# A change to a kernel

A Trainium2 kernel in raw Bass. Each change is traced through the code before it is run; then its result is given, and at the end why.

## The inputs

From the reference program:

~~~python
kernel_name = 'mk_gps_d1_gnn_r32_f3b2b7'
~~~

The reference program's inputs, by name, type and shape:

~~~text
x: float32 [3125, 256]
src: int32 [50000]
dst: int32 [50000]
edge_attr_64: float32 [50000, 64]
L0_gnn_W_fc: float32 [256, 256]
L0_gnn_W_e: float32 [64, 256]
L0_gnn_attn_h: float32 [8, 32]
L0_gnn_attn_e: float32 [8, 32]
L0_gnn_attn_t: float32 [8, 32]
L0_gnn_bias: float32 [8, 32]
L0_mix_Wqkv: float32 [768, 256]
L0_mix_bqkv: float32 [768]
L0_mix_Wproj: float32 [256, 256]
L0_mix_bproj: float32 [256]
L0_mix_temperature: float32 [1, 8, 1, 1]
L0_ffn_W_gat: float32 [256, 16]
L0_ffn_att_src: float32 [4, 4]
L0_ffn_att_dst: float32 [4, 4]
L0_ffn_b_gat: float32 [16]
L0_ffn_ln_gamma: float32 [16]
L0_ffn_ln_beta: float32 [16]
L0_ffn_W1: float32 [4, 256, 512]
L0_ffn_b1: float32 [4, 512]
L0_ffn_W2: float32 [4, 512, 256]
L0_ffn_b2: float32 [4, 256]
L0_ffn_edge_index: int32 [2, 32768]
~~~

## The kernel

This version passes the check below. Parts that the changes do not touch are left out, as marked.

~~~python
from contextlib import ExitStack
import concourse.bass as bass
from concourse import mybir
F32 = mybir.dt.float32
BF16 = mybir.dt.bfloat16
I32 = mybir.dt.int32
ALU = mybir.AluOpType
ACT = mybir.ActivationFunctionType
AX_X = mybir.AxisListType.X
RMAX = bass.bass_isa.ReduceOp.max
P = 128
N = 3125
T = (N + P - 1) // P
NT = T * P
C = 256
CB = C // P
H, D = 8, 32
HALF = H // CB
E = 50000
K4 = 4
GE = K4 * P
G1 = (E + GE - 1) // GE
# ... lines 23 to 32 left out
SC = float(D) ** 0.25
# ... lines 34 to 65 left out
def prepare(nc, io, keep, edge, dram):
    with ExitStack() as ctx:
# ... lines 68 to 82 left out
        vare, rstd, half = sb("vare", [P, T]), sb("rstd", [P, T]), sb("half", [P, T])
# ... lines 84 to 87 left out
        dsti, dstf, dstb = sb("dsti", [P, G1, K4], I32), sb("dstf", [P, G1, K4]), sb("dstb", [P, G1, K4])
        red, redall = sb("red", [P, H2X]), sb("redall", [P, H2X])
        rbase, rball = sb("rbase", [P, G1]), sb("rball", [P, G1])
        basef = sb("basef", [P, G1])
        ee = sb("ee", [P, T * PAIRS * 2, H])
        dri, drf, drb = sb("dri", [G1, GE], I32), sb("drf", [G1, GE]), sb("drb", [G1, GE])
        rowbase, relrow = sb("rowbase", [G1, 1]), sb("relrow", [G1, GE], BF16)
# ... lines 95 to 158 left out
        def _(pool):
# ... lines 160 to 171 left out
            for h in range(HALF):
# ... lines 173 to 180 left out
            for h in range(HALF):
# ... lines 182 to 199 left out
        def _(v):
# ... lines 201 to 203 left out
            for n, vec in enumerate((ah, at)):
                step(v.tensor_tensor(prod[:], wf[:, :, 0:C], vec[:].unsqueeze(1).broadcast_to([P, CB, C]), ALU.mult))
                step(v.tensor_reduce(wf[:, :, C + n * H:C + n * H + H],
                                     prod[:].rearrange("p c (h d) -> p c h d", h=H), AX_X, ALU.add))
            step(v.tensor_tensor(prod[:, 0, :], we[:], ae[:], ALU.mult))
            step(v.tensor_reduce(wee[:], prod[:, 0, :].rearrange("p (h d) -> p h d", h=H), AX_X, ALU.add))
# ... lines 210 to 219 left out
            v.tensor_scalar(vare[:], mv[:, :, 1], EPS_LN, None, ALU.add).then_inc(var_made, 1)
            step(v.tensor_copy(dstf[:], dsti[:]))
            step(v.tensor_scalar(dstb[:], dstf[:], 0.0, FAR, ALU.is_lt, ALU.mult))
            step(v.tensor_tensor(dstb[:], dstb[:], dstf[:], ALU.add))
# ... lines 224 to 227 left out
            step(v.tensor_tensor(drb[:], drb[:], drf[:], ALU.add))
# ... lines 229 to 250 left out
            step(v.tensor_tensor(edge.rel[:], dstf[:], basef[:].unsqueeze(2).broadcast_to([P, G1, K4]), ALU.subtract))
# ... lines 252 to 259 left out
            step(v.tensor_tensor(bound[:], redall[:, 0:H], redall[:, H:H2X], ALU.add))
            v.tensor_tensor(arg[:, :, 0, :], ehet[:, :, 0:H], wide(redall[:, 0:H]), ALU.subtract).then_inc(args_made, 1)
            step(v.tensor_tensor(arg[:, :, 1, :], et, wide(bound[:]), ALU.add))
# ... lines 263 to 306 left out
        def _(act):
# ... lines 308 to 334 left out
            act.activation(edge.e12[:, :, 0:H], ee[:, 0:G1 * K4, :], ACT.Exp).then_inc(e_ready, 1)
            act.activation(edge.e12[:, :, H:H2X], ee[:, 0:G1 * K4, :], ACT.Exp, scale=0.2).then_inc(e_ready, 1)
def attend(nc, io, keep, edge, dram):
    with ExitStack() as ctx:
# ... lines 339 to 344 left out
        idx = sb("idx", [P, G1 * K4], I32)
# ... lines 346 to 357 left out
        sq = sb("sq", [P, C])
        ss = [sb(f"ss{b}", [P, H]) for b in range(3)]
        rn = [sb(f"rn{b}", [P, H]) for b in range(3)]
        mhalf, rq = sb("mhalf", [P, H]), sb("rq", [P, H])
        both = sb("both", [P, 3 * C + H * TAIL])
        vt = [both[:, b * C:(b + 1) * C] for b in range(3)]
        tail = both[:, 3 * C:3 * C + H * TAIL].rearrange("p (h d) -> p h d", h=H)
        rec = both[:, 0:2 * C].rearrange("p (c n) -> p c n", c=CB)
        rem = rec
        mixT = both[:, 2 * C:4 * C].rearrange("p (c n) -> p c n", c=CB)
        phi = sb("phi", [P, 16 * H * D])
        kv = sb("kv", [P, CB, 4, P])
        kv16, kvlin, gram = sb("kv16", [P, CB, P]), sb("kvlin", [P, CB, P]), sb("gram", [P, CB, P])
        ksum, vsum = sb("ksum", [P, CB]), sb("vsum", [P, CB])
        farw, s1, s2 = sb("farw", [P, CB, 16]), sb("s1", [P, D]), sb("s2", [P, D])
        qn = sb("qn", [P, C])
        parts = [sb(f"part{n}", [P, CB, 2 * P], BF16) for n in range(3)]
        stack = [sb(f"stack{b}", [3 * D, H, 2 * P], BF16) for b in range(2)]
        qTs = [wqkv[:, :, C:2 * C], wqkv[:, :, 2 * C:3 * C]]
        psE, psP, psG = psum("psE"), psum("psP"), psum("psG")
        psS = [psum(f"psS{b}") for b in range(2)]
        acc = [psum("psKA"), psum("psKB")]
        accT = psum("psKC")
        psQ, psN = acc, accT
        dup = psG[:, 0:H * DUP].rearrange("p (h d) -> p h d", h=H)
        weight = psG[:, H * DUP:H * DUP + K4 * H].rearrange("p (k h) -> p k h", k=K4)
        feat = phi[:].rearrange("p (d h i) -> p h d i", d=16, h=H)
        ring = phi[:].rearrange("p (s j n) -> p s j n", s=8, j=2)
        diag = phi[:, 3584:3584 + P]
        kvt = phi[:, 0:1024].rearrange("p (c f) -> p c f", c=CB)
        twice = phi[:, 1024:1024 + 960].rearrange("p (d i) -> p d i", d=15)
        skew = bass.AP(phi[:].tensor, 1024 + 31, [[16 * H * D, P], [1, D], [63, 15]])
        loaded, filled, b_made, v_step, p_step = (sem("loaded"), sem("filled"), sem("b_made"), sem("v_step"),
                                                  sem("p_step"))
        idx_loaded = sem("idx_loaded")
        rel_loaded = [sem(f"rel_loaded{b}") for b in range(3)]
        etw_loaded = [sem(f"etw_loaded{b}") for b in range(3)]
        got_rows = [sem(f"got_rows{b}") for b in range(3)]
        ohT_made, et_found, et_taken = sem("ohT_made"), sem("et_found"), sem("et_taken")
        msg_made, scattered, added = sem("msg_made"), sem("scattered"), sem("added")
        projected, squared, ss_made, rn_made, rn_used = (sem("projected"), sem("squared"), sem("ss_made"),
                                                         sem("rn_made"), sem("rn_used"))
        phi_made, k_summed = sem("phi_made"), sem("k_summed")
        kv_laid, kv_turned, kv_copied = sem("kv_laid"), sem("kv_turned"), sem("kv_copied")
        qn_made, q_turned, q_copied, split_step, split_made, stacked = (
            sem("qn_made"), sem("q_turned"), sem("q_copied"), sem("split_step"), sem("split_made_q"), sem("stacked"))
        paired, pair_squared, valued = sem("paired"), sem("pair_squared"), sem("valued")
        gram_done, wq_made, norm_summed, mix_made, out_summed, x_added = (
            sem("gram_done"), sem("wq_made"), sem("norm_summed"), sem("mix_made"), sem("out_summed"), sem("x_added"))
# ... lines 407 to 412 stand in the diff
            return P * min(2, T - 2 * b)
        def tiles(b):
            return range(2 * b, min(T, 2 * b + 2))
        STACKS = 16 * 3 * HALF
        def head_of(r):
            return r // 8 * HALF + r % HALF, r % 8 // HALF * 2
        def chunk_of(i):
            return i // STEPS * 5 + i % STEPS // 4
        def slots_at(step):
            return range(step * QG // (NB * STEPS), (step + 1) * QG // (NB * STEPS))
        def slot_of(step):
            return KG + 1 + step * QG // (NB * STEPS)
        @block.sync
        def _(sp):
            sp.dma_start(idx[:], io["src"]).then_inc(idx_loaded, 16)
            def load(g):
                if g >= 3:
                    sp.wait_ge(ohT_made, g - 2)
                sp.dma_start(rel[g % 3][:], dram.rel[g:g + 1, :].broadcast_to([P, GE])).then_inc(rel_loaded[g % 3], 16)
                if g >= 3:
# ... lines 433 to 438 stand in the diff
            sp.dma_start(phi[:, 0:3 * C], io["bqkv"].broadcast_to([P, 3 * C])).then_inc(loaded, 16)
# ... lines 440 to 446 stand in the diff
            pool.wait_ge(p_step, 1)
            pool.wait_ge(idx_loaded, 16)
            def gather(g):
                if g >= 3:
                    pool.wait_ge(msg_made, g - 2)
                for k in range(K4):
                    col = g * K4 + k
                    pool.indirect_dma_start(out=got[g % 3][:, k, :], out_offset=None, in_=dram.table,
                                            in_offset=bass.IndirectOffsetOnAxis(ap=idx[:, col:col + 1], axis=0)
                                            ).then_inc(got_rows[g % 3], 16)
            def inverse_norm(n):
                pool.wait_ge(ss_made, n + 1)
                if n >= 3:
                    pool.wait_ge(rn_used, n - 2)
                pool.tensor_tensor(rn[n % 3][:], ss[n % 3][:], mhalf[:], ALU.pow).then_inc(rn_made, 1)
            norms_after = {0: [0], 1: [1], KG - 1: [T], KG + 1: [T + 1], KG + 3: [T + 2, T + 3]}
# ... lines 463 to 469 stand in the diff
                    inverse_norm(n)
        @block.vector
        def _(v):
            count = [0]
            def step(ins):
                ins.then_inc(v_step, 1)
                count[0] += 1
                return count[0]
            def need(n):
                v.wait_ge(v_step, n)
            def seq(ins):
                need(step(ins))
            def turn(g):
                v.wait_ge(rel_loaded[g % 3], 16 * (g // 3 + 1))
                if g >= 2:
                    v.wait_ge(et_found, g - 1)
                v.tensor_scalar(ohT[g % 2][:], rel[g % 3][:], keep.lane[:], None, ALU.is_equal).then_inc(ohT_made, 1)
            def one_hot(g):
                if g >= 2:
                    v.wait_ge(scattered, g - 1)
                step(v.tensor_tensor(oh[g % 2][:], keep.iota[:].unsqueeze(1).broadcast_to([P, K4, WN]),
                                     edge.rel[:, g, :].unsqueeze(2).broadcast_to([P, K4, WN]), ALU.is_equal))
            def edges(g):
                gb = got[g % 3]
                v.wait_ge(got_rows[g % 3], 16 * K4 * (g // 3 + 1))
                step(v.tensor_tensor(fac[:], gb[:, :, C:TF], edge.e12[:, g * K4:g * K4 + K4, :], ALU.mult))
                v.wait_ge(et_found, g + 1)
                v.tensor_reduce(tb[:], psE[:, 0:K4 * 3 * H2X].rearrange("p (k a r) -> p k r a", k=K4, a=3), AX_X, ALU.add
                                ).then_inc(et_taken, 1)
                if g + 2 < G1:
                    turn(g + 2)
                need(count[0])
                v.wait_ge(et_taken, g + 1)
                s = step(v.tensor_tensor(fac[:], fac[:], tb[:], ALU.mult))
                need(s)
                if g >= 2:
                    v.wait_ge(scattered, g - 1)
                s = step(v.tensor_tensor(msg[g % 2][:, :, C:C + H], fac[:, :, 0:H], fac[:, :, H:H2X], ALU.max))
                by = msg[g % 2][:, :, C:C + H]
                if g < KG:
                    by = weight
                    s = step(v.tensor_tensor(by, fac[:, :, 0:H], fac[:, :, H:H2X], ALU.max))
                need(s)
                v.tensor_tensor(msg[g % 2][:, :, 0:C].rearrange("p k (h d) -> p k h d", d=D),
                                gb[:, :, 0:C].rearrange("p k (h d) -> p k h d", d=D),
                                by.unsqueeze(3).broadcast_to([P, K4, H, D]),
                                ALU.mult).then_inc(msg_made, 1)
                if g >= 1:
                    add_window(g - 1)
                if g + 1 < G1:
                    one_hot(g + 1)
            def add_window(g):
# ... lines 522 to 526 left out
                v.tensor_tensor(to, to, psS[g % 2][:, 0:3 * WN].rearrange("p (c n) -> p c n", c=3), ALU.add
                                ).then_inc(added, 1)
            def sum_squares(n):
                floor = EPS_N ** 2 if n < T else (EPS_N / SC) ** 2
                v.wait_ge(squared, n + 1)
                if n >= 3:
                    v.wait_ge(rn_made, n - 2)
                seq(v.tensor_reduce(ss[n % 3][:], sq[:].rearrange("p (h d) -> p h d", h=H), AX_X, ALU.add))
                v.tensor_scalar(ss[n % 3][:], ss[n % 3][:], floor, None, ALU.max).then_inc(ss_made, 1)
            def features(t):
# ... lines 537 to 547 left out
                window = bass.AP(psG[:].tensor, 0, [[512, P], [DUP, H], [1, 16], [1, D]])
# ... lines 549 to 574 left out
            v.tensor_scalar(temp[:], temp[:], SC, None, ALU.mult).then_inc(b_made, 1)
            sum_squares(0)
            sum_squares(1)
            for t in range(T):
# ... lines 579 to 581 left out
                sum_squares(t + 2)
            v.wait_ge(k_summed, T)
            step(v.memset(diag[:], 0.0))
            def lay(half):
                step(v.tensor_scalar(farw[:, half, :], accT[:, half * TAIL:half * TAIL + 16], 0.5 * SC ** 2, None,
                                     ALU.mult))
                seq(v.tensor_scalar(kvt[:, half, :], acc[half][:], 0.5 * SC ** 2, None, ALU.mult))
# ... lines 589 to 591 left out
                seq(v.tensor_reduce(s1[:], kvt[:, half, D:512].rearrange("p (d i) -> p i d", i=D), AX_X, ALU.add))
                seq(v.tensor_reduce(s2[:], skew, AX_X, ALU.add))
                seq(v.tensor_tensor(s1[:], s1[:], s2[:], ALU.add))
                seq(v.tensor_tensor(s1[:].rearrange("p (a i) -> p a i", a=2), s1[:].rearrange("p (a i) -> p a i", a=2),
                                    farw[:, half, :].unsqueeze(1).broadcast_to([P, 2, 16]), ALU.add))
                v.tensor_tensor(kvt[:, half, 0:D], kvt[:, half, 0:D], s1[:], ALU.subtract).then_inc(kv_laid, 1)
            def copy_back(n, to, col):
                v.wait_ge(kv_turned, n + 1)
                v.tensor_copy(to, psG[:, col * P:col * P + P]).then_inc(kv_copied, 1)
# ... lines 601 to 606 left out
            edges(KG)
# ... lines 608 to 611 left out
            for half in range(CB):
                at = CB * TAIL + half * (D + 1)
                for h in range(HALF):
                    step(v.tensor_scalar(gram[D * h:D * h + D, half, D * h:D * h + D], accT[D * h:D * h + D, at:at + D],
                                         0.5 * SC ** 2 / N, None, ALU.mult))
                step(v.tensor_scalar(ksum[:, half:half + 1], accT[:, at + D:at + D + 1], SC ** 3 / N, None, ALU.mult))
                step(v.tensor_scalar(vsum[:, half:half + 1], accT[:, (half + 1) * TAIL - 1:(half + 1) * TAIL], SC ** 4,
                                     None, ALU.mult))
                for h in range(HALF):
                    hh = HALF * half + h
                    last = v.tensor_copy(diag[D * h:D * h + D, 16 * hh:16 * hh + 16], farw[D * h:D * h + D, half, :])
                last.then_inc(kv_laid, 1)
                copy_back(8 + 2 * half, kv16[:, half, :], 0)
                seq(v.memset(diag[:], 0.0))
                for h in range(HALF):
                    last = v.tensor_scalar(diag[D * h:D * h + D, D * h:D * h + D],
                                           accT[D * h:D * h + D, half * TAIL + 16:half * TAIL + 16 + D],
                                           SC ** 3, None, ALU.mult)
                last.then_inc(kv_laid, 1)
                copy_back(9 + 2 * half, kvlin[:, half, :], 1)
                seq(v.memset(diag[:], 0.0))
            def scaled(t):
                n = T + t
                v.wait_ge(rn_made, n + 1)
                if t >= 1:
                    v.wait_ge(qn_made, t)
                v.tensor_tensor(rq[:], rn[n % 3][:], temp[:], ALU.mult).then_inc(rn_used, 1)
                v.wait_ge(rn_used, n + 1)
                if t >= 1:
                    v.wait_ge(q_turned, t)
                v.tensor_tensor(qn[:].rearrange("p (h d) -> p h d", h=H), raw[n % 3][:].rearrange("p (h d) -> p h d", h=H),
                                rq[:].unsqueeze(2).broadcast_to([P, H, D]), ALU.mult).then_inc(qn_made, 1)
            def split(b):
                w = width(b)
                whole = qTs[b % 2][:, :, 0:w]
                v.wait_ge(q_copied, 2 * b + len(tiles(b)))
                if b >= 1:
                    v.wait_ge(stacked, STACKS * b)
                if b >= 2:
                    v.wait_ge(mix_made, b - 1)
                v.tensor_copy(parts[0][:, :, 0:w], whole).then_inc(split_step, 1)
                v.wait_ge(split_step, 3 * b + 1)
                v.tensor_tensor(rem[:, :, 0:w], whole, parts[0][:, :, 0:w], ALU.subtract).then_inc(split_step, 1)
                v.wait_ge(split_step, 3 * b + 2)
                v.tensor_copy(parts[1][:, :, 0:w], rem[:, :, 0:w]).then_inc(split_step, 1)
                v.wait_ge(split_step, 3 * b + 3)
                v.tensor_tensor(parts[2][:, :, 0:w], rem[:, :, 0:w], parts[1][:, :, 0:w], ALU.subtract
                                ).then_inc(split_made, 1)
            def weigh(b):
                w = width(b)
                v.wait_ge(gram_done, b + 1)
                v.wait_ge(split_made, min(NB, b + 2))
                if b >= 1:
                    v.wait_ge(mix_made, b)
                for half in range(CB):
# ... lines 667 to 678 stand in the diff
                if b >= 1:
                    v.wait_ge(out_summed, b)
                need(inverted[b])
                for half in range(CB):
                    last = v.scalar_tensor_tensor(mixT[:, half, 0:w], psN[:, half * 2 * P:half * 2 * P + w],
                                                  vsum[:, half:half + 1], rec[:, half, 0:w], ALU.add, ALU.mult)
                last.then_inc(mix_made, 1)
            def add_mix(b):
                n = len(tiles(b))
                v.wait_ge(out_summed, b + 1)
                to = keep.x[:, 2 * b:2 * b + n, :]
                v.tensor_tensor(to, to, psG[:, 0:n * C].rearrange("p (t c) -> p t c", t=n), ALU.add).then_inc(x_added, 1)
            inverted = {}
            scaled(0)
            scaled(1)
            sum_squares(T + 2)
# ... lines 695 to 722 stand in the diff
            def square(n):
                act.wait_ge(projected, n + 1)
                if 3 <= n < T + 3:
                    act.wait_ge(rn_used, n - 2)
                if n >= T + 3:
                    act.wait_ge(qn_made, n - T - 2)
                act.copy(raw[n % 3][:], psP[:, 0:C])
                if n < T:
                    if n >= 3:
                        act.wait_ge(k_summed, n - 2)
                    act.mul(vt[n % 3], psP[:, C:2 * C], 1.0 / N)
                if n >= 1:
                    act.wait_ge(ss_made, n)
                act.activation(sq[:], psP[:, 0:C], ACT.Square).then_inc(squared, 1)
            def turned(t):
                b, i = t // 2, t % 2
                act.wait_ge(q_turned, t + 1)
                if b >= 2 and i == 0:
                    act.wait_ge(valued, (b - 2) * 5 + 1)
                    act.wait_ge(wq_made, b - 1)
# ... lines 743 to 757 stand in the diff
                if i >= 8:
                    act.wait_ge(valued, chunk_of(i - 8) + 1)
                pair = psQ[i % 2][:].rearrange("p (j n) -> p j n", j=2)
                n = 2 if r < STEPS - 1 else 1
                act.activation(ring[:, i % 8, 0:n, 0:w], pair[:, 0:n, 0:w], ACT.Square).then_inc(pair_squared, 1)
            for n in range(T + 2):
                square(n)
            turned(0)
# ... lines 766 to 783 stand in the diff
                pe.wait_ge(ohT_made, g + 1)
                pe.wait_ge(etw_loaded[g % 3], 16 * (g // 3 + 1))
                if g >= 1:
                    pe.wait_ge(et_taken, g)
                for k in range(K4):
                    last = pe.matmul(psE[:, k * 3 * H2X:(k + 1) * 3 * H2X], ohT[g % 2][:, k * P:k * P + P], etw[g % 3][:],
                                     start=True, stop=True)
                last.then_inc(et_found, 1)
            def scatter(g):
                pe.wait_ge(msg_made, g + 1)
                if g >= 2:
                    pe.wait_ge(added, g - 1)
                to = psS[g % 2]
                for c in range(CB):
                    for k in range(K4):
                        pe.matmul(to[:, c * WN:c * WN + WN], msg[g % 2][:, k, c * P:c * P + P], oh[g % 2][:, k, :],
                                  start=(k == 0), stop=(k == K4 - 1))
                for k in range(K4):
                    last = pe.matmul(to[32 * k:32 * k + 32, CB * WN:CB * WN + WN], msg[g % 2][:, k, C:MSG],
                                     oh[g % 2][:, k, :], start=True, stop=True)
                last.then_inc(scattered, 1)
            def project(n):
                t = n % T
                lo, hi = (C, 3 * C) if n < T else (0, C)
                if n >= 1:
                    pe.wait_ge(squared, n)
                for c in range(CB):
                    pe.matmul(psP[:, 0:hi - lo], keep.xT[:, c, t * P:t * P + P], wqkv[:, c, lo:hi], start=(c == 0),
                              stop=False)
                pe.matmul(psP[:, 0:hi - lo], selm[:] if t == T - 1 else sel3[:], b3[:, lo:hi], start=False, stop=True
                          ).then_inc(projected, 1)
            def sum_keys(t):
                last_tile = t == T - 1
                pe.wait_ge(phi_made, t + 1)
                for half in range(CB):
                    for h in range(HALF):
                        hh = HALF * half + h
                        rows = slice(D * h, D * h + D)
                        pe.matmul(acc[half][rows, :], vt[t % 3][:, hh * D:hh * D + D],
                                  phi[:].rearrange("p (d h i) -> p h d i", d=16, h=H)[:, hh, :, :],
                                  start=False, stop=last_tile, skip_group_check=True)
                    for h in range(HALF):
                        hh = HALF * half + h
                        rows = slice(D * h, D * h + D)
                        pe.matmul(accT[rows, half * TAIL:(half + 1) * TAIL], vt[t % 3][:, hh * D:hh * D + D],
                                  tail[:, hh, :], start=False, stop=last_tile, skip_group_check=True)
                    for h in range(HALF):
                        hh = HALF * half + h
                        rows = slice(D * h, D * h + D)
                        at = CB * TAIL + half * (D + 1)
# ... lines 834 to 836 left out
            def turn_back(n, block_in, col):
                if n >= 1:
                    pe.wait_ge(kv_copied, n)
                pe.transpose(psG[:, col * P:col * P + P], block_in, keep.ident[:]).then_inc(kv_turned, 1)
            def turn_q(t):
                pe.wait_ge(qn_made, t + 1)
                pe.wait_ge(squared, min(2 * T, T + 2 * (t // 2) + 2))
                if t >= 1:
                    pe.wait_ge(q_copied, t)
                for c in range(CB):
                    last = pe.transpose(psP[:, c * P:c * P + P], qn[:, c * P:c * P + P], keep.ident[:])
                last.then_inc(q_turned, 1)
            def pair(b, r):
                i, w, p = b * STEPS + r, width(b), b % 2
                if r == 0:
                    pe.wait_ge(stacked, STACKS * (b + 1))
# ... lines 853 to 855 left out
                if r < STEPS - 1:
                    h, d0 = head_of(r)
                    for j in range(2):
                        last = pe.matmul(to[:, j * 2 * P:j * 2 * P + w], edge.pairs[0:3 * D, (d0 + j) * P:(d0 + j + 1) * P],
                                         stack[p][:, h, 0:w], start=True, stop=True)
                else:
                    for h in range(H):
                        last = pe.matmul(to[:, 0:w], edge.far[0:3 * D, FAR0 - 16 * h:FAR0 - 16 * h + P], stack[p][:, h, 0:w],
                                         start=(h == 0), stop=(h == H - 1))
                last.then_inc(paired, 1)
            def values(b, q):
                w, p = width(b), b % 2
# ... lines 868 to 874 left out
                if q < 4:
                    i = b * STEPS + 4 * q
                    half, d0 = q // 2, q % 2 * 2
                    pe.wait_ge(pair_squared, i + 4)
                    for j in range(2):
                        for hl in range(HALF):
# ... lines 881 to 883 left out
                else:
                    i = b * STEPS + STEPS - 1
# ... lines 886 to 890 left out
            def grams(b):
                w = width(b)
                if b >= 1:
                    pe.wait_ge(x_added, b)
                for half in range(CB):
                    last = pe.matmul(psG[:, half * 2 * P:half * 2 * P + w], gram[:, half, :], qTs[b % 2][:, half, 0:w],
                                     start=True, stop=True)
                last.then_inc(gram_done, 1)
            def norms(b):
                w = width(b)
                pe.wait_ge(wq_made, b + 1)
                for half in range(CB):
                    last = pe.matmul(psG[:, half * 2 * P:half * 2 * P + w], keep.ones[:], rec[:, half, 0:w],
                                     start=True, stop=True)
                last.then_inc(norm_summed, 1)
            def out(b):
                pe.wait_ge(mix_made, b + 1)
                for i in range(len(tiles(b))):
                    for half in range(CB):
                        last = pe.matmul(psG[:, i * C:i * C + C], mixT[:, half, i * P:i * P + P], wproj[:, half, :],
                                         start=(half == 0), stop=(half == CB - 1))
                last.then_inc(out_summed, 1)
            find(0)
            pe.wait_ge(b_made, 1)
            for bank in (acc[0], acc[1], accT):
                for c in range(2):
                    pe.matmul(bank[:, c * 2 * P:(c + 1) * 2 * P], gram[:, 0, :], gram[:].rearrange("p c n -> p (c n)"),
                              start=True, stop=False, skip_group_check=True)
            project(0)
            project(1)
            for t in range(T):
                find(2 * t + 1)
                scatter(2 * t)
                project(t + 2)
                sum_keys(t)
                find(2 * t + 2)
                scatter(2 * t + 1)
            pe.wait_ge(kv_laid, 1)
            for dg in range(4):
                turn_back(dg, kvt[:, 0, dg * P:dg * P + P], dg % 2)
            pe.wait_ge(kv_laid, 2)
            for dg in range(4):
                turn_back(4 + dg, kvt[:, 1, dg * P:dg * P + P], dg % 2)
            find(KG + 1)
            scatter(KG)
            for half in range(CB):
                for j in range(2):
                    pe.wait_ge(kv_laid, CB + 2 * half + j + 1)
                    turn_back(8 + 2 * half + j, diag[:], j)
            turn_q(0)
            turn_q(1)
            pe.wait_ge(q_copied, 2)
            project(T + 2)
# ... lines 944 to 974 stand in the diff
            return ctx.enter_context(nc.sbuf_tensor(name, shape, dt))
        def psum(name):
            return ctx.enter_context(nc.psum_tensor(name, [P, 512], F32))
        def sem(name):
            return ctx.enter_context(nc.semaphore(name))
        sums = [sb(f"sums{b}", [P, CB, P]) for b in range(2)]
        dens = [sb(f"dens{b}", [P, P]) for b in range(2)]
        rden = sb("rden", [P, H])
        part = sb("part", [P, C])
        bias, bias2 = sb("bias", [P, C]), sb("bias2", [P, C])
        stats, agg = sb("stats_c", [P, 6]), sb("agg_c", [P, 2])
        mv = sb("mv_c", [P, T, 2])
        vare, rstd, half = sb("vare_c", [P, T]), sb("rstd_c", [P, T]), sb("half_c", [P, T])
        xn = [sb(f"xn_c{b}", [P, C]) for b in range(2)]
        xt = [sb(f"xt_c{b}", [P, CB, P]) for b in range(2)]
        wg = sb("wg", [P, CB, HC + 2 * H2])
        as_, ad = sb("as_", [P, HC]), sb("ad", [P, HC])
        prod = sb("prod_c", [P, CB, HC])
        amax = sb("amax", [P, H2])
        er, lor_i, lor = sb("er", [G2, GE], I32), sb("lor_i", [G2, GE], I32), sb("lor", [G2, GE], BF16)
        psG = [psum(f"psG{b}") for b in range(2)]
        psX = [psum(f"psXc{b}") for b in range(2)]
        psH = [psum(f"psH{b}") for b in range(2)]
        loaded, v_step, p_step = sem("loaded_c"), sem("v_step_c"), sem("p_step_c")
        staged, turned, joined = sem("staged"), sem("turned"), sem("joined")
        var_made, rstd_made = sem("var_made_c"), sem("rstd_made_c")
        xn_made, xn_turned, xt_copied, h_summed, h_copied = (sem("xn_made_c"), sem("xn_turned_c"), sem("xt_copied_c"),
                                                             sem("h_summed"), sem("h_copied"))
        weights_made, amax_made, stored, amax_all = (sem("weights_made_c"), sem("amax_made"), sem("stored_c"),
                                                     sem("amax_all"))
        edges_loaded, lo_made = sem("edges_loaded"), sem("lo_made")
        block = ctx.enter_context(nc.Block())
        @block.sync
        def _(sp):
            sp.dma_start(bias[:], io["bias"].broadcast_to([P, C])).then_inc(loaded, 16)
            sp.dma_start(bias2[:], io["bproj"].broadcast_to([P, C])).then_inc(loaded, 16)
            sp.dma_start(wg[:, :, 0:HC], io["W_gat"].rearrange("(c p) n -> p c n", p=P)).then_inc(loaded, 16)
            sp.dma_start(as_[:], io["att_src"].broadcast_to([P, HC])).then_inc(loaded, 16)
            sp.dma_start(ad[:], io["att_dst"].broadcast_to([P, HC])).then_inc(loaded, 16)
            sp.dma_start(er[:], io["dst2"]).then_inc(edges_loaded, 16)
            sp.wait_ge(lo_made, 1)
            sp.dma_start(dram.lorow, lor[:]).then_inc(stored, 16)
            sp.wait_ge(stored, 16)
        @block.gpsimd
        def _(pool):
            step = Chain(pool, p_step)
            step(pool.memset(half[:], -0.5))
            pool.wait_ge(var_made, 1)
            pool.tensor_tensor(rstd[:], vare[:], half[:], ALU.pow).then_inc(rstd_made, 1)
# ... lines 1024 to 1026 left out
        def _(act):
            def stage(t, b, first):
                if not first:
                    wait(act, turned, t - 1)
# ... lines 1031 to 1055 left out
        def _(v):
            step = Chain(v, v_step)
            v.wait_ge(loaded, 80)
            step(v.tensor_tensor(bias[:], bias[:], bias2[:], ALU.add))
            for n, vec in enumerate((as_, ad)):
                step(v.tensor_tensor(prod[:], wg[:, :, 0:HC], vec[:].unsqueeze(1).broadcast_to([P, CB, HC]), ALU.mult))
                v.tensor_reduce(wg[:, :, HC + n * H2:HC + n * H2 + H2],
                                prod[:].rearrange("p c (h x) -> p c h x", h=H2), AX_X, ALU.add
# ... lines 1064 to 1068 left out
            def join(t, b):
                wait(v, turned, t + 1)
                xr = keep.x[:, bass.ds(t, 1), :].rearrange("p a c -> p (a c)")
                step(v.tensor_scalar(rden[:], psG[b][:, C:C + H], TINY, None, ALU.max))
                step(v.reciprocal(rden[:], rden[:]))
                step(v.tensor_tensor(part[:].rearrange("p (h d) -> p h d", h=H),
                                     psG[b][:, 0:C].rearrange("p (h d) -> p h d", h=H),
                                     rden[:].unsqueeze(2).broadcast_to([P, H, D]), ALU.mult))
                step(v.tensor_tensor(part[:], part[:], bias[:], ALU.add))
                step(v.tensor_tensor(xr, xr, part[:], ALU.add))
# ... lines 1079 to 1088 left out
            v.tensor_scalar(vare[:], mv[:, :, 1], EPS_LN, None, ALU.add).then_inc(var_made, 1)
# ... lines 1090 to 1107 left out
        def _(pe):
            def turn(t, b, first):
# ... lines 1110 to 1112 left out
                for c in range(CB):
                    pe.transpose(psG[b][:, c * P:c * P + P], sums[b][:, c, :], keep.ident[:])
                pe.matmul(psG[b][:, C:C + H], dens[b][:], keep.sel8[:], start=True, stop=True).then_inc(turned, 1)
# ... lines 1116 to 1142 left out
def finish(nc, io, keep, dram):
    with ExitStack() as ctx:
# ... lines 1145 to 1174 left out
        mean, var, rstd, half = sb("mean", [P, T]), sb("var", [P, T]), sb("rstd_e", [P, T]), sb("half_e", [P, T])
# ... lines 1176 to 1198 left out
        for u in range(len(units) + 1):
            n_down = blocks[units[u - 1][0]][1] if u else 0
            for j in range(4):
                if u < len(units):
                    pieces.append(("up", u, j))
                if j < n_down:
                    pieces.append(("down", u - 1, j))
                    downs.append((u - 1, j))
# ... lines 1207 to 1292 left out
        def _(v):
            count = [0]
            def step(ins):
                ins.then_inc(v_step, 1)
                count[0] += 1
                return count[0]
            def need(n):
                v.wait_ge(v_step, n)
            def seq(ins):
                need(step(ins))
# ... lines 1303 to 1306 left out
            seq(v.tensor_tensor(arg[:, 2], hd[:, :, R2:R2 + H2], am, ALU.add))
# ... lines 1308 to 1348 left out
            def keep_y(p):
# ... lines 1350 to 1353 left out
                v.tensor_tensor(ystore[:, tile_of(u, i), x, :], ps2[n % 3][:, 0:C], b2[:, x, :], ALU.add
                                ).then_inc(y_made, 1)
            def edges(g, made, after):
# ... lines 1357 to 1366 left out
                s = step(v.tensor_reduce(tb[:], tm[:], AX_X, ALU.add))
# ... lines 1368 to 1397 left out
            step(v.tensor_tensor(num[:], agg[:, :, 0:HC], own[:], ALU.add))
            seq(v.tensor_tensor(den[:], agg[:, :, HC:R2], exs[:], ALU.add))
            seq(v.tensor_scalar(den[:], den[:], 1e-16, None, ALU.add))
            s = step(v.reciprocal(den[:], den[:]))
# ... lines 1402 to 1406 left out
            seq(v.tensor_tensor(num[:], num[:], bg[:].unsqueeze(1).broadcast_to([P, T, HC]), ALU.add))
            s = step(v.tensor_reduce(mean[:], num[:], AX_X, ALU.add))
# ... lines 1409 to 1416 left out
            seq(v.tensor_reduce(var[:], sq, AX_X, ALU.add))
            v.tensor_scalar(var[:], var[:], 1.0 / HC, EPS_LN, ALU.mult, ALU.add).then_inc(var_made, 1)
# ... lines 1419 to 1423 left out
            s = step(v.tensor_tensor(num[:], num[:], bet[:].unsqueeze(1).broadcast_to([P, T, HC]), ALU.add))
            breathe()
            need(s)
            seq(v.tensor_reduce(sc[:], num[:].rearrange("p t (h x) -> p t x h", x=X), AX_X, ALU.add))
# ... lines 1428 to 1441 left out
            seq(v.tensor_reduce(rank[:], beat[:], AX_X, ALU.add))
# ... lines 1443 to 1446 left out
            seq(v.tensor_reduce(total[:], gate[:], AX_X, ALU.add))
            seq(v.reciprocal(total[:], total[:]))
# ... lines 1449 to 1451 left out
            def add_bias(t):
                xr = keep.x[:, t, :]
                for x in range(X):
                    seq(v.scalar_tensor_tensor(xr, b2[:, x, :], gate[:, t, x:x + 1], xr, ALU.mult, ALU.add))
            def add_kept(t):
                xr = keep.x[:, t, :]
                for x in range(X):
                    ins = v.scalar_tensor_tensor(xr, ystore[:, t, x, :], gate[:, t, x:x + 1], xr, ALU.mult, ALU.add)
# ... lines 1460 to 1463 left out
            for n, p in enumerate(gated):
# ... lines 1465 to 1472 left out
                v.scalar_tensor_tensor(xr, ps2[d % 3][:, 0:C], gate[:, t, x:x + 1], xr, ALU.mult, ALU.add
# ... lines 1474 to 1550 left out
class Edge:
    def __init__(self, nc, ctx):
# ... lines 1553 to 1556 left out
        self.e12 = sb("e12", [P, G1 * K4, H2X])
        self.base = sb("base", [P, G1], I32)
        self.rel = sb("rel", [P, G1, K4], BF16)
        self.acc = sb("acc", [P, CB + 1, NW])
class Scratch:
    def __init__(self, nc):
        self.table = nc.dram_tensor("source_table", [NT, TF], F32).ap()
        self.et = nc.dram_tensor("target_scores", [NW, 3 * H2X], BF16).ap()
        self.rel = nc.dram_tensor("relative_rows", [G1, GE], BF16).ap()
# ... lines 1566 to 1577 left out
def kernel(**inputs):
# ... lines 1579 to 1585 left out
    src = pad(a["src"], G1 * GE).reshape(G1 * K4, P).T
    dstrow = pad(a["dst"], G1 * GE, -1).reshape(G1, GE)
    dst = dstrow.reshape(G1, K4, P).transpose(2, 0, 1)
# ... lines 1589 to 1616 left out
~~~

## The check

Each version is built for the chip and then run in the instruction-level simulator with its race detector on. The run must end, and the outputs must be finite and agree with the reference within bounds. A version can fail by a data race, a semaphore race, a deadlock, NaN or inf, wrong values, a read of memory that it has not written, or a refusal by the build. The simulator fills memory that was never written with NaN and refuses most reads of bytes that still belong to an earlier tile.

## Change 1, to the kernel above

~~~diff
--- before.py
+++ after.py
@@ -407,6 +407,8 @@
         block = ctx.enter_context(nc.Block())
         NB = (T + 1) // 2
         STEPS = 17
+        LAG = 2
+        SPLIT_AT = 9
         KG = 2 * T
         QG = G1 - KG - 1
         def width(b):
@@ -433,6 +435,18 @@
                     sp.wait_ge(et_found, g - 2)
                 base = sp.value_load(edge.base[0:1, g:g + 1], min_val=0, max_val=NT - 1)
                 sp.dma_start(etw[g % 3][:], dram.et[bass.ds(base, WN), :]).then_inc(etw_loaded[g % 3], 16)
+            def restack(b):
+                w = width(b)
+                sp.wait_ge(split_made, b + 1)
+                if b >= 2:
+                    sp.wait_ge(paired, (b - 1) * STEPS)
+                for n in range(3):
+                    for h in range(HALF):
+                        sp.dma_start(stack[b % 2][D * n:D * n + D, h::HALF, 0:w], parts[n][D * h:D * h + D, :, 0:w]
+                                     ).then_inc(stacked, 16)
+            restack_before = {KG + 5: [0]}
+            for b in range(NB - 1):
+                restack_before.setdefault(min(G1, slot_of(b * STEPS + SPLIT_AT + 1) + 3), []).append(b + 1)
             load(0)
             load(1)
             sp.dma_start(wqkv[:], io["WqkvT"].rearrange("(c p) n -> p c n", p=P)).then_inc(loaded, 16)
@@ -440,7 +454,11 @@
             sp.dma_start(wproj[:], io["WprojT"].rearrange("(c p) n -> p c n", p=P)).then_inc(loaded, 16)
             sp.dma_start(temp[:], io["temp"].broadcast_to([P, H])).then_inc(loaded, 16)
             for g in range(2, G1):
+                for b in restack_before.get(g, ()):
+                    restack(b)
                 load(g)
+            for b in restack_before.get(G1, ()):
+                restack(b)
         @block.gpsimd
         def _(pool):
             pool.memset(mhalf[:], -0.5).then_inc(p_step, 1)
@@ -463,7 +481,7 @@
             for n in range(2, T):
                 norms_after.setdefault(2 * n - 1, []).append(n)
             for b in range(NB - 2):
-                norms_after.setdefault(slot_of(b * STEPS + 14) + 1, []).extend(T + t for t in tiles(b + 2))
+                norms_after.setdefault(slot_of(b * STEPS + 12) + 1, []).extend(T + t for t in tiles(b + 2))
             for g in range(G1):
                 gather(g)
                 for n in norms_after.get(g, ()):
@@ -667,12 +685,11 @@
                     last = v.scalar_tensor_tensor(rec[:, half, 0:w], psG[:, half * 2 * P:half * 2 * P + w],
                                                   ksum[:, half:half + 1], qTs[b % 2][:, half, 0:w], ALU.add, ALU.mult)
                 last.then_inc(wq_made, 1)
-            def invert(b):
+            def invert(b, half):
                 w = width(b)
                 v.wait_ge(norm_summed, b + 1)
-                seq(v.tensor_scalar(rec[:, :, 0:w], psG[:].rearrange("p (c n) -> p c n", c=CB)[:, :, 0:w], SC ** 4, None,
-                                    ALU.add))
-                step(v.reciprocal(rec[:, :, 0:w], rec[:, :, 0:w]))
+                seq(v.tensor_scalar(rec[:, half, 0:w], psG[:, half * 2 * P:half * 2 * P + w], SC ** 4, None, ALU.add))
+                step(v.reciprocal(rec[:, half, 0:w], rec[:, half, 0:w]))
             def quotient(b):
                 w = width(b)
                 v.wait_ge(valued, (b + 1) * 5)
@@ -695,28 +712,28 @@
             sum_squares(T + 3)
             split(0)
             for b in range(NB + 1):
-                for r in range(STEPS if b < NB else 5):
+                for r in range(STEPS if b < NB else 7):
                     if b < NB:
                         for g in slots_at(b * STEPS + r):
                             edges(KG + 1 + g)
                     if r == 3 and b >= 1:
                         quotient(b - 1)
-                    if r == 4 and b >= 1:
+                    if r == 6 and b >= 1:
                         add_mix(b - 1)
                     if b == NB:
                         continue
                     if b + 1 < NB:
-                        if r in (5, 7) and 2 * b + 2 + (r - 5) // 2 < T:
-                            scaled(2 * b + 2 + (r - 5) // 2)
-                        if r == 11:
+                        if r in (3, 5) and 2 * b + 2 + (r - 3) // 2 < T:
+                            scaled(2 * b + 2 + (r - 3) // 2)
+                        if r == SPLIT_AT:
                             split(b + 1)
-                    if r == 12:
+                    if r == 11:
                         weigh(b)
-                    if r == 14:
-                        invert(b)
+                    if r in (14, 15):
+                        invert(b, r - 14)
                         inverted[b] = count[0]
-                    if r in (13, 15) and 2 * b + 4 + (r - 13) // 2 < T:
-                        sum_squares(T + 2 * b + 4 + (r - 13) // 2)
+                    if r in (10, 12) and 2 * b + 4 + (r - 10) // 2 < T:
+                        sum_squares(T + 2 * b + 4 + (r - 10) // 2)
             add_window(G1 - 1)
         @block.scalar
         def _(act):
@@ -743,15 +760,6 @@
                     act.wait_ge(split_made, b - 1)
                 act.copy(qTs[b % 2][:, :, i * P:i * P + P], psP[:, 0:C].rearrange("p (c n) -> p c n", c=CB)
                          ).then_inc(q_copied, 1)
-            def restack(b):
-                w = width(b)
-                act.wait_ge(split_made, b + 1)
-                if b >= 2:
-                    act.wait_ge(paired, (b - 1) * STEPS)
-                for n in range(3):
-                    for h in range(HALF):
-                        act.dma_start(stack[b % 2][D * n:D * n + D, h::HALF, 0:w], parts[n][D * h:D * h + D, :, 0:w]
-                                      ).then_inc(stacked, 16)
             def square_pair(b, r):
                 i, w = b * STEPS + r, width(b)
                 act.wait_ge(paired, i + 1)
@@ -766,18 +774,15 @@
             turned(1)
             square(T + 2)
             square(T + 3)
-            restack(0)
             act.wait_ge(kv_copied, 12)
             for b in range(NB):
                 for r in range(STEPS):
                     square_pair(b, r)
                     if b + 1 < NB:
-                        if r in (7, 9) and 2 * b + 2 + (r - 7) // 2 < T:
-                            turned(2 * b + 2 + (r - 7) // 2)
-                        if r == 13:
-                            restack(b + 1)
-                    if r in (12, 14) and 2 * b + 4 + (r - 12) // 2 < T:
-                        square(T + 2 * b + 4 + (r - 12) // 2)
+                        if r in (5, 7) and 2 * b + 2 + (r - 5) // 2 < T:
+                            turned(2 * b + 2 + (r - 5) // 2)
+                    if r in (9, 11) and 2 * b + 4 + (r - 9) // 2 < T:
+                        square(T + 2 * b + 4 + (r - 9) // 2)
         @block.tensor
         def _(pe):
             def find(g):
@@ -944,31 +949,32 @@
             project(T + 3)
             pe.wait_ge(kv_copied, 12)
             for b in range(NB + 1):
-                for r in range(STEPS if b < NB else 5):
+                for r in range(STEPS if b < NB else 6):
                     i = b * STEPS + r
-                    if b < NB:
-                        for g in slots_at(i):
+                    for g in slots_at(i - LAG) if i >= LAG else ():
+                        if g < QG:
                             if KG + 2 + g < G1:
                                 find(KG + 2 + g)
                             scatter(KG + 1 + g)
+                    if b < NB:
                         pair(b, r)
                     if b < NB and r in (5, 9, 13):
                         values(b, (r - 5) // 4)
                     if b >= 1 and r in (1, 2):
                         values(b - 1, 2 + r)
-                    if r == 3 and b >= 1:
+                    if r == 5 and b >= 1:
                         out(b - 1)
                     if b == NB:
                         continue
-                    if r == 11:
+                    if r == 10:
                         grams(b)
                     if r == 13:
                         norms(b)
-                    if b + 1 < NB and r in (7, 9) and 2 * b + 2 + (r - 7) // 2 < T:
-                        turn_q(2 * b + 2 + (r - 7) // 2)
-                    if r in (12, 14) and 2 * b + 4 + (r - 12) // 2 < T:
+                    if b + 1 < NB and r in (5, 7) and 2 * b + 2 + (r - 5) // 2 < T:
+                        turn_q(2 * b + 2 + (r - 5) // 2)
+                    if r in (9, 11) and 2 * b + 4 + (r - 9) // 2 < T:
                         pe.wait_ge(q_copied, 2 * b + 4)
-                        project(T + 2 * b + 4 + (r - 12) // 2)
+                        project(T + 2 * b + 4 + (r - 9) // 2)
 def combine(nc, io, keep, edge, dram):
     with ExitStack() as ctx:
         def sb(name, shape, dt=F32):
~~~

### Trace

1. Hunks in order.
- Constants: LAG=2, SPLIT_AT=9.
- sync: gains `restack` (reads `parts`, writes `stack`, waits `split_made`/`paired`, increments `stacked`) and the `restack_before` table.
- gpsimd: norms placed at `slot_of(b*STEPS + 12) + 1`, previously 14.
- vector: `invert` is split per half (psG, `rec`). The tail runs 7 trips. add_mix moves to r=6, scaled to 3/5, split to 9, weigh to 11, invert to 14/15, sum_squares to 10/12.
- scalar: loses `restack`; turned moves to 5/7, square to 9/11.
- tensor: find/scatter lag two steps. The tail runs 6 trips. out moves to 5, grams to 10, turn_q to 5/7, project to 9/11.

2. Numbers: T=25, G1=98, KG=50, QG=47, NB=13, STEPS=17, so 221 steps, HALF=4 and STACKS=192. One restack is 3*4=12 DMAs at 16 each, which is 192. The last block, b=12, has w=128.

3. Does the lag drop or repeat a scatter? The slot at step s is s*47//221. Slot 0 falls at step 4 (5*47=235), so PE handles it at i=6. The last slot, 46, falls at step 220 (10340//221=46, next 47), so PE handles it at i=222, which is b=13, r=1, inside the 6 trips. `slots_at(221)` is range(47,47) and `slots_at(224)` is range(47,47), since 225*47=10575 gives 47. All 47 are scattered once, and `add_window(G1 - 1)` finds scattered=98.

4. Can the lag deadlock vector? Slots lie 4 or 5 steps apart. `edges(g)` at vector step s needs find(g) and scatter(g-1). PE issues both at the previous slot's step plus 2, hence at step s-2 or earlier. In turn PE at step s needs edges only from vector step s-2. `find` waits `et_taken` of g, which edges(g-1) gives before that scatter. The buffers hold as well: `msg[g % 2]` waits `scattered, g - 1`, `oh` for g+1 is rewritten only once scattered reaches g, and `psS` waits `added, g - 1`. The lag adds no cycle by itself.

5. SP now interleaves restack with loads, so does restack(b+1) starve vector before split(b+1)? For b=0: slot_of(10)=51+2=53, so restack(1) stands before load(56). Split(1) is at step 9, after edges(51) and (52) (slots 0 and 1, steps 4 and 9). Edges(52) needs turn(54), and load(55) is already issued. For b=5: step 95 gives 51+20=71, before load(74); edges up to 70 need load(72). For b=11: step 197 gives 51+41=92, before load(95); edges up to 91 need load(93). In general loads through slot_of+2 precede the wait and slot_of+1 suffices. The keys are 55, 56, ..., 95, all below 98, so nothing is skipped and the order rises.

6. Is restack(0) at load(55) reachable? load(54) waits `ohT_made, 52` (turn(51), in edges(49)) and `et_found, 52` (find(51), PE's `find(KG + 1)` before the loop). Split(0) comes after edges(50), which needs turn(52). SP gets there, and pair(0,0) receives stacked=192.
 For a later pair(b,0), SP must pass load(slot_of+2), waiting et_found of slot_of, that is find(slot_of-1). PE issues that with the lagged scatter of slot_of-2, well within the previous block.

7. `stack` and `parts` ordering: restack(b) waits `paired, (b-1)*STEPS`, so all reads of the same buffer in block b-2 are finished. Split(b) overwrites `parts` only after `stacked, STACKS * b`. As restack(b+1) needs split_made of b+2 and that split waits for the full 192*(b+1), two restacks never fill each other's count. The Trainium skill's DMA page says only the full increment means landed data; the waits here are for full totals.

8. The scalar engine lost its wait on `split_made, 1`. Could square_pair(0,7) write ring slot 7 (columns 3584 on) over vector's last `memset(diag[:])`, which follows kv_copied=12? Scalar waits `paired, i + 1`; pair(0,0) waits stacked; SP's DMAs wait split_made, which vector increments after the `seq` memset. That chain closes it.

9. psG within a block: out(b-1) at PE 5 waits mix_made b (vector 3). Add_mix at vector 6 waits out_summed. Grams at PE 10 waits x_added b. Weigh at vector 11 waits gram_done, norms at PE 13 waits wq_made, and invert at vector 14/15 waits norm_summed. The next out follows quotient, which has `need(inverted[b])`. `inverted[b]` is set last at r=15 and so covers both reciprocals. Tail: PE r=5 does out(12), vector r=6 does add_mix(12); both ranges reach them.

10. `rec`: each half has its own `seq` tensor_scalar then reciprocal, on columns `half*2*P : +w`, the same columns norms wrote. norm_summed comes after both matmuls, so PE's reads of both halves are over. Split(b+1) writes `rem` (the same bytes) after mix_made b, and weigh(b) waits split_made of b+2. At r=9 versus r=11 the order remains split, then weigh.

11. Query chain, block b. Scaled(2b+2) at vector 3 waits rn_made T+2b+3, q_turned 2b+2. turn_q at PE 5 waits qn_made and squared T+2b+4 (previous block's r=11). Turned at scalar 5 waits q_turned. Scaled(2b+3) at vector 5 waits that first turn_q, at PE 5, whose own needs stop at vector 3. The second turn_q and copy are at 7, and split at 9 needs q_copied 2b+4. Project at PE 9 needs q_copied 2b+4, and square follows at scalar 9. Sum_squares at vector 10 comes next; the second project at PE 11 needs squared T+2b+5 from scalar 9. Square at scalar 11 waits ss_made T+2b+5 from vector 10, and vector 12 follows. No edge points backward.

12. qTs reuse: turned(2b+2) waits wq_made b and split_made b, which cover weigh(b-1), grams(b-1) through gram_done, and split(b-1). `raw`: square(T+2b+5) waits qn_made 2b+3, given by scaled(2b+2), the reader of that buffer.

13. Pool: the b=0 key is 53+1=54, after keys 51 and 53, so n stays in order. Inverse_norm(T+5) waits ss_made from vector 12; vector up to step 12 uses gathers up to 53, and 54 is already issued. It also waits rn_used T+3 from scaled(2), at vector 3. Last key: b=10, 182*47//221=38, so 90, below 98.

14. Lines 853–855 and 868–874, with pair's and values' own waits, are left out. Values positions did not move, and quotient stays at r=3, before values(b,0) at 5.

15. Weighing: no cycle, missing order or lost piece appears. The riskiest new access is the SP restack into `stack` between loads; `sp.wait_ge(paired, (b - 1) * STEPS)` with split's stacked wait closes it, and the +3 slot margin keeps loads ahead. The forecast is a pass, with the unseen PE waits as remaining doubt.

Verdict before the run: it passes the check (chance of passing: 88 in 100).

### Result

The version passed the check. It also gave the right result on a Trainium2 chip.

## Why change 1 passed

A near version deadlocked:

~~~text
DeadlockException: Deadlock detected!
simulate(): machine quiescent with 55 timeline(s) still parked — deadlock:
  core 0 I-11272: parked on SemWait { wait: SyncWait { sync_type: semaphore, id: 168, ant_name: Some("stacked"), wait_mode: sem_ge_imm, wait_value: Some(192), wait_reg: None }, receive_overhead_ns: 29 }
  core 0 I-11292: par
~~~

From that version to this one:

~~~diff
--- before.py
+++ after.py
@@ -445,5 +445,5 @@
                         sp.dma_start(stack[b % 2][D * n:D * n + D, h::HALF, 0:w], parts[n][D * h:D * h + D, :, 0:w]
                                      ).then_inc(stacked, 16)
-            restack_before = {min(G1, KG + 6): [0]}
+            restack_before = {KG + 5: [0]}
             for b in range(NB - 1):
                 restack_before.setdefault(min(G1, slot_of(b * STEPS + SPLIT_AT + 1) + 3), []).append(b + 1)
~~~

The easiest place to break is the first restack, now queued on SP between loads. The last find that PE issues before its loop over `b` is `find(KG + 1)`, find(51), so `et_found` stands at 52 there. `find(52)` comes inside the loop at i=6, after `pair(0, 0)`, which waits `stacked` at 192.

With `restack_before = {KG + 5: [0]}`, SP has passed load(54), which waits `et_found` 52, and then issues restack(0). Its 12 DMAs bring `stacked` to 192, pair(0, 0) runs, find(52) follows, and load(55) can pass its wait for 53.

The near version's key is 56. SP must pass load(55) first, which waits `et_found` 53. That needs find(52), behind pair(0, 0), which waits for the DMAs SP has not issued. The message shows a wait on `stacked` for 192. It names no engine; likely it is PE's pair(0, 0), since vector stops earlier, at scaled(3), on `q_turned` 3, before split(1).

Later restacks hold because key slot_of+3 follows loads whose finds PE issues in the block before. The rule, that an in-order queue may not put a producer behind a wait that needs its own consumer, comes from the code and the message.

The trace in hindsight. Step 6 decided it: load(54) waits "et_found, 52 (find(51), PE's `find(KG + 1)` before the loop)". It did not add that load(55) would already be too late, which is the near version's fault.

Step 13 is false in a number: "vector up to step 12 uses gathers up to 53". Through step 12 the slots are 0 and 1, as 13*47//221 is 2, so the last is `edges(52)` and gathers reach 52. The order it argued stands with more room.

Step 14 left the unseen waits in `pair` and `values` open; the pass shows they cause no deadlock in this run.

To carry over. When DMAs move onto a queue that also issues loads with waits, find the last load ahead of them and check that its wait is met by work issued before the first instruction that needs those DMAs; one load later can close a cycle.
